# A change to a kernel

A Trainium2 kernel in Tile. Each change is traced through the code before it is run; then its result is given, and at the end why.

## The inputs

The reference program's inputs, by name, type and shape:

~~~text
L0_attn_x: float32 [1, 2048, 256]
L0_attn_W_qkv: float32 [256, 768]
L0_attn_W_o: float32 [256, 256]
L0_ffn_w_gate_up: float32 [2048, 256]
L0_ffn_w_proj: float32 [256, 1024]
L1_attn_Wq: float32 [256, 256]
L1_attn_bq: float32 [256]
L1_attn_Wk: float32 [256, 256]
L1_attn_bk: float32 [256]
L1_attn_Wv: float32 [256, 256]
L1_attn_bv: float32 [256]
L1_attn_Wo: float32 [256, 256]
L1_attn_bo: float32 [256]
L1_ffn_w_gate: float32 [256, 1024]
L1_ffn_w_up: float32 [256, 1024]
L1_ffn_w_down: float32 [1024, 256]
~~~

## The kernel

This version passes the check below. Parts that the changes do not touch are left out, as marked.

~~~python
from collections import deque
from contextlib import ExitStack
import ml_dtypes
import numpy as np
import concourse.bass as bass
import concourse.tile as tile
from concourse import mybir
from concourse._compat import with_exitstack
from concourse.masks import make_identity
F32 = mybir.dt.float32
BF16 = mybir.dt.bfloat16
AF = mybir.ActivationFunctionType
# ... lines 13 to 15 left out
P = 128
S = 2048
E = 256
DC = E // P
H = 16
D = E // H
SLOT = 32
G = 4
F = 1024
FC = F // P
# ... lines 26 to 31 stand in the diff
@with_exitstack
def macaron_kernel(ctx: ExitStack, tc: tile.TileContext, a, out):
    nc = tc.nc
    cpool = ctx.enter_context(tc.tile_pool(name="const", bufs=1))
    wpool = ctx.enter_context(tc.tile_pool(name="weights", bufs=1))
    xpool = ctx.enter_context(tc.tile_pool(name="x", bufs=1))
    ps2 = ctx.enter_context(tc.tile_pool(name="ps2", bufs=2, space=PSUM))
    ps3 = ctx.enter_context(tc.tile_pool(name="ps3", bufs=3, space=PSUM))
    ps1 = ctx.enter_context(tc.tile_pool(name="ps1", bufs=1, space=PSUM))
    def ps_pair(name):
        return ps2.tile([P, 2, CH], F32, tag="pair", name=name)
    def ps_one(name):
        return ps3.tile([P, CH], F32, tag="one", name=name)
    def ps_acc(name):
        return ps1.tile([P, CH], F32, tag="acc", name=name)
# ... lines 47 to 56 left out
    xs = [xpool.tile([P, DC, CH], F32, tag=f"x{c}", name=f"x{c}") for c in range(NCH)]
    xns = [xpool.tile([P, DC, CH], F32, tag=f"xn{c}", name=f"xn{c}") for c in range(NCH)]
# ... lines 59 to 62 left out
    ident = cpool.tile([P, P], F32, name="ident")
# ... lines 64 to 76 left out
    ones_m = cpool.tile([P, P], F32, name="ones_m")
    nc.vector.memset(ones_m, 1.0)
    eps_ln = cpool.tile([P, 1], F32, name="eps_ln")
    nc.vector.memset(eps_ln, 1e-5)
    eps_rms = cpool.tile([P, 1], F32, name="eps_rms")
    nc.vector.memset(eps_rms, 4 * float(np.finfo(np.float32).eps))
    lpool = ctx.enter_context(tc.tile_pool(name="ln", bufs=1))
    ffn0_scope = ExitStack()
    w0pool = ffn0_scope.enter_context(tc.tile_pool(name="weights0", bufs=1, side="right"))
    wgu0 = w0pool.tile([P, DC, 2 * F], F32, name="wgu0")
    wp0 = w0pool.tile([P, FC, E], F32, name="wp0")
    slope4 = w0pool.tile([P, H], F32, name="slope4")
# ... lines 89 to 91 left out
    block_of = w0pool.tile([P, P], BF16, name="block_of")
    later_block = w0pool.tile([P, P], BF16, name="later_block")
    raw_scope = ExitStack()
    rp = raw_scope.enter_context(tc.tile_pool(name="quant_raw", bufs=6))
    qp = raw_scope.enter_context(tc.tile_pool(name="quant", bufs=3))
    def quantize(i):
        if i < 4 * DC:
            n, dc = (0, 2, 1, 3)[i // DC], i % DC
            raw = rp.tile([P, 512], F32, tag="raw", name=f"raw{i}")
            nc.sync.dma_start(
                out=raw, in_=a["w_gu0"][dc * P : (dc + 1) * P, n * 512 : (n + 1) * 512]
            )
            dst = wgu0[:, dc, n * 512 : (n + 1) * 512]
        else:
            n = i - 4 * DC
            raw = rp.tile([P, 2, E], F32, tag="raw", name=f"raw{i}")
            nc.sync.dma_start(
                out=raw,
                in_=a["w_p0"][n * 2 * P : (n + 1) * 2 * P, :].rearrange("(fc p) d -> p fc d", p=P),
            )
            raw = raw.rearrange("p f d -> p (f d)")
            dst = wp0[:, 2 * n : 2 * n + 2, :].rearrange("p f d -> p (f d)")
        wb = qp.tile([P, 512], BF16, tag="wb", name=f"wb{i}")
        nc.vector.tensor_copy(wb, raw)
        aw = qp.tile([P, 512], BF16, tag="aw", name=f"aw{i}")
# ... lines 117 to 122 stand in the diff
        sc = qp.tile([P, 512], BF16, tag="sc", name=f"sc{i}")
        nc.vector.tensor_scalar(sc, ps, 1.0 / 64.0, 1e-8, ALU.mult, ALU.max)
        big = qp.tile([P, 512], BF16, tag="big", name=f"big{i}")
        nc.vector.scalar_tensor_tensor(big, sc, 257.0 / 512.0, aw, ALU.mult, ALU.is_lt)
        q = qp.tile([P, 512], BF16, tag="q", name=f"q{i}")
        nc.vector.tensor_tensor(q, big, sg, ALU.mult)
        wh = qp.tile([P, 512], BF16, tag="wh", name=f"wh{i}")
        nc.vector.tensor_tensor(wh, q, sc, ALU.mult)
# ... lines 131 to 137 stand in the diff
        wqkv = wpool.tile([P, DC, 3 * E], F32, tag="wqkv", name=f"wqkv{layer}")
        nc.sync.dma_start(out=wqkv, in_=a[f"w_qkv{layer}"].rearrange("(dc p) f -> p dc f", p=P))
        wo = wpool.tile([P, G // 2, E], F32, tag="wo", name=f"wo{layer}")
        nc.sync.dma_start(out=wo, in_=a[f"w_o{layer}"].rearrange("(q p) d -> p q d", p=P))
        return wqkv, wo
# ... lines 143 to 154 stand in the diff
            x, xn = xs[c], xns[c]
            s = lpool.tile([P, CH], F32, tag="s", bufs=2, name=f"s_{name}")
            nc.gpsimd.tensor_tensor(s, x[:, 0, :], x[:, 1, :], ALU.add)
            yield
            pm = ps_one(f"pm_{name}")
            nc.tensor.matmul(pm, lhsT=mean_m, rhs=s, start=True, stop=True)
            xc = lpool.tile([P, DC, CH], F32, tag="xc", name=f"xc_{name}")
            nc.vector.tensor_tensor(
                xc, x, pm.unsqueeze(1).to_broadcast([P, DC, CH]), ALU.subtract
            )
            nc.scalar.activation(xn, xc, AF.Square)
            v = lpool.tile([P, CH], F32, tag="s", bufs=2, name=f"v_{name}")
            nc.gpsimd.tensor_tensor(v, xn[:, 0, :], xn[:, 1, :], ALU.add)
# ... lines 168 to 178 stand in the diff
    def gate_up(xn, wgu, f, name):
        pg = ps_pair(f"pg_{name}")
        for half in range(2):
            for dc in range(DC):
                nc.tensor.matmul(
                    pg[:, half, :],
                    lhsT=wgu[:, dc, half * F + f * P : half * F + (f + 1) * P],
                    rhs=xn[:, dc, :],
                    start=dc == 0,
# ... lines 188 to 196 stand in the diff
                rhs=h[:, f, :],
# ... lines 198 to 204 stand in the diff
        nc.scalar.activation(sl, pg[:, 0, :], AF.Silu)
        nc.vector.tensor_tensor(to, sl, pg[:, 1, :], ALU.mult)
    def steps0(c, h, hp, name):
        ss = hp.tile([P, CH], F32, tag="ss", bufs=2, name=f"ss_{name}")
        for f in range(FC):
            member(xns[c], wgu0, f, h[:, f, :], hp, name)
            if f == 0:
                nc.gpsimd.tensor_tensor(ss, h[:, f, :], h[:, f, :], ALU.mult)
            else:
                sq = hp.tile([P, CH], F32, tag="sq", bufs=2, name=f"sq_{name}_{f}")
                nc.scalar.activation(sq, h[:, f, :], AF.Square)
                nc.gpsimd.tensor_tensor(ss, ss, sq, ALU.add)
            yield
        return ss
# ... lines 219 to 230 stand in the diff
            yield
    def steps1(c, h, hp, name, sparse):
        for q in range(FC // 4):
            hr = hp.tile([P, 4, CH], F32, tag="hr", bufs=2, name=f"hr_{name}_{q}")
            for r in range(4):
                member(xns[c], w1[0], 4 * q + r, hr[:, r, :], hp, name)
                if r == 3:
                    sparse.append(sparsify(h[:, 4 * q : 4 * q + 4, :], hr, hp, f"{name}_{q}"))
                yield
    def sparsify(h, hr, hp, name):
        ab = hp.tile([P, 4, CH], F32, tag="ab", bufs=1, name=f"ab_{name}")
        nc.scalar.activation(ab, hr, AF.Abs)
        ge = hp.tile([P, 6, CH], BF16, tag="ge", bufs=2, name=f"ge_{name}")
        at = 0
        for m in range(3):
# ... lines 246 to 252 left out
            at += n
            if m == 0:
                yield
        ct = hp.tile([P, 4, CH], BF16, tag="ct", bufs=2, name=f"ct_{name}")
        nc.gpsimd.tensor_tensor(ct[:, 0, :], ge[:, 0, :], ge[:, 1, :], ALU.add)
        nc.gpsimd.tensor_tensor(ct[:, 0, :], ct[:, 0, :], ge[:, 2, :], ALU.add)
        nc.gpsimd.tensor_tensor(ct[:, 1, :], ge[:, 0, :], ge[:, 3, :], ALU.subtract)
        nc.gpsimd.tensor_tensor(ct[:, 1, :], ct[:, 1, :], ge[:, 4, :], ALU.subtract)
        yield
        nc.vector.tensor_tensor(ct[:, 2:4, :], ge[:, 1:3, :], ge[:, 3:5, :], ALU.add)
        nc.vector.tensor_tensor(ct[:, 2, :], ct[:, 2, :], ge[:, 5, :], ALU.subtract)
        nc.vector.tensor_tensor(ct[:, 3, :], ct[:, 3, :], ge[:, 5, :], ALU.add)
        bounds = ((2.0, ALU.is_ge), (-1.0, ALU.is_le), (0.0, ALU.is_le), (1.0, ALU.is_le))
# ... lines 266 to 332 stand in the diff
        VW = D + 1
        with ExitStack() as st:
            kv = st.enter_context(tc.tile_pool(name=f"kv{layer}", bufs=1))
            ap = st.enter_context(tc.tile_pool(name=f"at{layer}", bufs=2))
            kT = [
                kv.tile([P, G, CH], F32, tag=f"kT{c}", name=f"kT{layer}_{c}") for c in range(NCH)
            ]
            va = [
# ... lines 341 to 446 stand in the diff
                if n not in mxs:
# ... lines 448 to 464 stand in the diff
                    else:
                        junk = ap.tile(
                            [P, CH], BF16, tag="junk", bufs=1, name=f"jk{layer}_{n}_{t}_{hh}"
                        )
                        nc.vector.tensor_tensor_reduce(
                            out=junk[:, 0:w],
                            in0=pq,
                            in1=mask_w[:, CH - w : CH],
                            scale=1.0,
                            scalar=MASK,
                            op0=ALU.add,
# ... lines 476 to 510 stand in the diff
                kc, t = divmod(kb, T)
                lo = t * P if kc == c else 0
# ... lines 513 to 525 stand in the diff
                kc, t = divmod(kb, T)
                lo = t * P if kc == c else 0
# ... lines 528 to 540 stand in the diff
                    for i in range(2):
                        h = 4 * g + 2 * hp + i
                        nc.scalar.activation(
                            pT[:, i, lo:CH],
                            ps[:, i, lo:CH],
                            AF.Exp,
                            bias=alibi[:, h, off : off + 1],
                            scale=0.25,
                        )
                else:
                    nc.scalar.activation(pT[:, :, lo:CH], ps[:, :, lo:CH], AF.Exp, scale=0.25)
                if kc == c:
# ... lines 553 to 562 left out
            def av_part(n, kb, pTs, part):
                c, g = divmod(n, G)
                kc, t = divmod(kb, T)
                lo = t * P if kc == c else 0
# ... lines 567 to 604 left out
            def output(c, dc):
                po = ps_one(f"pwo{layer}_{c}_{dc}")
                for q in range(G // 2):
                    nc.tensor.matmul(
                        po,
                        lhsT=wo[:, q, dc * P : (dc + 1) * P],
                        rhs=zs[c][:, q, :],
                        start=q == 0,
                        stop=q == G // 2 - 1,
                    )
                if layer == 0:
                    nc.vector.tensor_tensor(xs[c][:, dc, :], po, xs[c][:, dc, :], ALU.add)
                else:
                    nc.vector.scalar_tensor_tensor(
# ... lines 619 to 643 stand in the diff
                later.append((now[0] + steps, fn, args))
            def run_due(all_of=False):
                while True:
                    due = [x for x in later if all_of or x[0] <= now[0]]
                    if not due:
# ... lines 649 to 674 stand in the diff
            last = None
            def turned(n):
                if n % 2 == 1:
                    c, q = divmod(n // 2, G // 2)
                    at(2, turn_back, c, q)
# ... lines 680 to 716 stand in the diff
            av_part(*last, 0)
            av_part(*last, 1)
            turned(last[0])
            run_due(all_of=True)
            background.extend(held)
            held.clear()
    def ending(c, stage):
        if stage == "f3":
            nc.sync.dma_start(
                out=out[:, c * CH : (c + 1) * CH].rearrange("(dc p) s -> p dc s", p=P), in_=xs[c]
# ... lines 727 to 740 stand in the diff
    for t, k in (
        (slope4, "slope4"), (base4, "base4"), (alibi, "alibi"), (jcol, "jcol"),
        (block_of, "block_of"), (later_block, "later_block"),
    ):
# ... lines 745 to 751 stand in the diff
    w1pool = ctx.enter_context(tc.tile_pool(name="weights1", bufs=1))
    wgu1 = w1pool.tile([P, DC, 2 * F], F32, name="wgu1")
    nc.sync.dma_start(out=wgu1, in_=a["w_gu1"].rearrange("(dc p) f -> p dc f", p=P))
    wd1 = w1pool.tile([P, FC, E], F32, name="wd1")
    nc.sync.dma_start(out=wd1, in_=a["w_d1"].rearrange("(fc p) d -> p fc d", p=P))
# ... lines 757 to 770 stand in the diff
    base = (np.arange(NCH) * CH + CH // 2).astype(f32)
    p = np.arange(P)[:, None, None]
    off = np.arange(T * NCH)[None, None, :]
    rel = (p + P * (off - (NCH - 1) * T) - CH // 2).astype(f32)
    theta = np.power(10000.0, -(np.arange(0, D, 2) / D)).astype(f32).repeat(2)
    angles = np.arange(S, dtype=f32)[:, None] * theta[None, :]
    sign = np.tile(np.array([-1.0, 1.0], f32), D // 2)
    b = np.arange(P)[:, None] % SLOT
    block = np.arange(P)[None, :] // SLOT
    block_of = (b == block).astype(ml_dtypes.bfloat16)
    later_block = np.where((b > block) & (b < P // SLOT), f32(MASK), f32(0))
    def by_tile(v):
        return np.ascontiguousarray(v.reshape(S // P, P, D).transpose(1, 0, 2))
    return {
        "block_of": block_of,
        "later_block": later_block.astype(ml_dtypes.bfloat16),
        "slope4": np.tile(4 * slopes, (P, 1)),
        "base4": np.tile((4 * slopes)[None, :] * base[:, None], (P, 1, 1)),
# ... lines 789 to 795 left out
def kernel(**inputs):
# ... lines 797 to 800 left out
    v = {k: np.asarray(x) for k, x in inputs.items()}
    def grouped(w):
        return w.reshape(FC // 4, P, 4, -1).transpose(0, 2, 1, 3).reshape(F, -1)
    arrays = {
        "xT": v["L0_attn_x"][0].T,
        "w_gu0": v["L0_ffn_w_gate_up"].T,
        "w_p0": v["L0_ffn_w_proj"].T,
        "w_qkv0": v["L0_attn_W_qkv"],
        "w_o0": _pairs(v["L0_attn_W_o"]),
        "w_gu1": np.concatenate(
            [grouped(v["L1_ffn_w_gate"].T).T, grouped(v["L1_ffn_w_up"].T).T], axis=1
        ),
        "w_d1": grouped(v["L1_ffn_w_down"]),
# ... lines 814 to 820 stand in the diff
    arrays.update(_constants())
    arrays = {f"in_{k}": np.ascontiguousarray(x) for k, x in arrays.items()}
    nc = _bacc.Bacc("TRN2", target_bir_lowering=False, num_devices=1)
    args = {
        k[3:]: nc.dram_tensor(k, x.shape, _mybir.dt.from_np(x.dtype), kind="ExternalInput").ap()
        for k, x in arrays.items()
    }
    out = nc.dram_tensor("out_dram", (E, S), F32, kind="ExternalOutput").ap()
# ... lines 829 to 831 left out
    return np.ascontiguousarray(r.results[0]["out_dram"].T)[None]
~~~

## The check

Each version is built for the chip and then run in the instruction-level simulator with its race detector on. The run must end, and the outputs must be finite and agree with the reference within bounds. A version can fail by a data race, a semaphore race, a deadlock, NaN or inf, wrong values, a read of memory that it has not written, or a refusal by the build. The simulator fills memory that was never written with NaN and refuses most reads of bytes that still belong to an earlier tile. Tile gives a tile its slot at its first write; tiles of one tag take their slots in the order in which the code first writes them, while other ready work may be reordered; a deadlock over slots is found when the kernel is built. The race detector takes semaphore waits and drains, with what follows from them, as order. Queue order serves between TensorE's matmuls and transposes, except in the row-tile case below; on another engine it does not order a compute instruction's write after an earlier compute instruction's read, whatever the distance. It also counts as data races, when nothing orders them, two engines on one PSUM bank and 32-partition quadrant, reads included; two matmuls from different row tiles of one tiling mode into one bank and quadrant; and two Pool instructions in which different Q7 cores both read or both write the same 16 partitions, the cores being counted from each operand's start partition. A wait on an engine's compute instruction covers its earlier compute instructions. Most reads of SBUF or PSUM bytes last written under another tensor's name are refused, padding included.

## Change 1, to the kernel above

~~~diff
--- before.py
+++ after.py
@@ -26,6 +26,8 @@
 CH = 512
 NCH = S // CH
 T = CH // P
+ORDER = (1, 2, 3, 0)
+HALF = 64
 MASK = -1.0e30
 RB = D
 RM = D + 1
@@ -117,6 +119,7 @@
         nc.scalar.activation(aw, wb, AF.Abs)
         sg = qp.tile([P, 512], BF16, tag="sg", name=f"sg{i}")
         nc.scalar.activation(sg, wb, AF.Sign)
+        yield
         ps = ps_one(f"psq{i}")
         nc.tensor.matmul(ps, lhsT=half_m, rhs=aw, start=True, stop=True)
         yield
@@ -131,7 +134,7 @@
         df = qp.tile([P, 512], BF16, tag="df", name=f"df{i}")
         nc.vector.tensor_tensor(df, wh, wb, ALU.subtract)
         wq = qp.tile([P, 512], BF16, tag="wq", name=f"wq{i}")
-        nc.vector.tensor_tensor(wq, wb, df, ALU.add)
+        nc.gpsimd.tensor_tensor(wq, wb, df, ALU.add)
         nc.scalar.copy(dst, wq)
         yield
     def load_attn(layer):
@@ -143,12 +146,28 @@
     background = deque()
     held = deque()
     pending = [0] * NCH
+    def draw(work):
+        while work and next(work[0], "end") == "end":
+            work.popleft()
     def pull():
-        if background and next(background[0], "end") == "end":
-            background.popleft()
+        draw(background)
     def ready(c):
         while pending[c]:
             pull()
+    def root(ps, eps, scale, name):
+        tt = lpool.tile([P, CH // SLOT, SLOT], F32, tag="tt", name=f"tt_{name}")
+        nc.vector.transpose(tt.rearrange("p b s -> p (b s)"), ps)
+        r = lpool.tile([P, CH // SLOT], F32, tag="r", bufs=2, name=f"r_{name}")
+        nc.scalar.activation(r, tt[:, :, 0], AF.Sqrt, bias=eps, scale=scale)
+        return r
+    def spread(r, name):
+        nc.vector.reciprocal(r, r)
+        sd = lpool.tile([P, CH], F32, tag="sd", bufs=2, name=f"sd_{name}")
+        nc.vector.transpose(
+            sd.rearrange("p (b s) -> p b s", s=SLOT),
+            r.unsqueeze(2).to_broadcast([P, CH // SLOT, SLOT]),
+        )
+        return sd
     def layernorm(c, name):
         pending[c] += 1
         def pieces():
@@ -168,11 +187,11 @@
             yield
             pv = ps_one(f"pv_{name}")
             nc.tensor.matmul(pv, lhsT=mean_m, rhs=v, start=True, stop=True)
-            sd = lpool.tile([P, CH], F32, tag="s", bufs=2, name=f"sd_{name}")
-            nc.scalar.activation(sd, pv, AF.Sqrt, bias=eps_ln)
-            nc.vector.reciprocal(sd, sd)
+            r = root(pv, eps_ln, 1.0, f"ln_{name}")
             yield
-            nc.vector.tensor_tensor(xn, xc, sd.unsqueeze(1).to_broadcast([P, DC, CH]), ALU.mult)
+            sd = spread(r, f"ln_{name}")
+            for dc in range(DC):
+                nc.gpsimd.tensor_tensor(xn[:, dc, :], xc[:, dc, :], sd, ALU.mult)
             pending[c] -= 1
             yield
         return pieces()
@@ -188,9 +207,8 @@
                     stop=dc == DC - 1,
                 )
         return pg
-    def down(h, w, dc, name):
-        po = ps_one(f"po_{name}_{dc}")
-        for f in range(FC):
+    def down(po, h, w, dc, fs):
+        for f in fs:
             nc.tensor.matmul(
                 po,
                 lhsT=w[:, f, dc * P : (dc + 1) * P],
@@ -198,7 +216,6 @@
                 start=f == 0,
                 stop=f == FC - 1,
             )
-        return po
     def member(xn, wgu, f, to, hp, name):
         pg = gate_up(xn, wgu, f, f"{name}_{f}")
         sl = hp.tile([P, CH], F32, tag="sl", bufs=2, name=f"sl_{name}_{f}")
@@ -219,12 +236,13 @@
     def tail0(c, h, ss, hp, name):
         pss = ps_one(f"pss_{name}")
         nc.tensor.matmul(pss, lhsT=ones_m, rhs=ss, start=True, stop=True)
-        inv = hp.tile([P, CH], F32, tag="inv", name=f"inv_{name}")
-        nc.scalar.activation(inv, pss, AF.Sqrt, bias=eps_rms, scale=4.0 / F)
-        nc.vector.reciprocal(inv, inv)
+        r = root(pss, eps_rms, 4.0 / F, f"rms_{name}")
+        yield
+        inv = spread(r, f"rms_{name}")
         yield
         for dc in range(DC):
-            po = down(h, wp0, dc, name)
+            po = ps_one(f"po_{name}_{dc}")
+            down(po, h, wp0, dc, range(FC))
             y = hp.tile([P, CH], F32, tag="y", bufs=2, name=f"y_{name}_{dc}")
             nc.vector.tensor_tensor(y, po, inv, ALU.mult)
             nc.gpsimd.tensor_tensor(xs[c][:, dc, :], y, xs[c][:, dc, :], ALU.add)
@@ -266,67 +284,58 @@
         for r in (2, 3, 0, 1):
             bound, op = bounds[r]
             nc.vector.scalar_tensor_tensor(h[:, r, :], ct[:, r, :], bound, hr[:, r, :], op, ALU.mult)
-            if r == 3:
+            if r == 2:
                 yield
         yield
-    def tail1(c, h, name):
-        yield
-        for dc in range(DC):
-            po = down(h, w1[1], dc, name)
-            nc.vector.scalar_tensor_tensor(
-                xs[c][:, dc, :], po, 0.5, xs[c][:, dc, :], ALU.mult, ALU.add
-            )
-            yield
+    def tail1(c, h, name, at_end):
+        pos = [ps_acc(f"po_{name}_0"), ps_one(f"po_{name}_1")]
+        for fs in (range(FC // 2), range(FC // 2, FC)) if at_end else (range(FC),):
+            for dc in range(DC):
+                down(pos[dc], h, w1[1], dc, fs)
+                if fs[-1] == FC - 1:
+                    nc.vector.scalar_tensor_tensor(
+                        xs[c][:, dc, :], pos[dc], 0.5, xs[c][:, dc, :], ALU.mult, ALU.add
+                    )
+                yield
     def feed_forwards(stages):
         with tc.tile_pool(name=f"ffn_{stages[0][1]}", bufs=1) as hp:
             tail = None
-            for s, (kind, stage) in enumerate(stages):
-                when = (0, 1, 3) if kind == 0 else (0, 2, 4)
-                for c in range(NCH):
+            sparse = deque()
+            for s, (kind, stage, order) in enumerate(stages):
+                for c in order:
                     ready(c)
                     name = f"{stage}_{c}"
                     h = hp.tile([P, FC, CH], F32, tag="h", bufs=2, name=f"h_{name}")
-                    sparse = deque()
                     if kind == 0:
                         work = steps0(c, h, hp, name)
                     else:
                         work = steps1(c, h, hp, name, sparse)
                     for f in range(FC):
                         next(work)
-                        if tail:
-                            if f in tail[0]:
-                                next(tail[1])
+                        draw(sparse)
+                        if tail and f in tail[0]:
+                            next(tail[1])
                             if f == tail[0][-1]:
                                 tail[2]()
                                 tail = None
-                        for k in range(2):
-                            if sparse and next(sparse[0], "end") == "end":
-                                sparse.popleft()
-                        if quants:
-                            for k in range(2):
-                                next(quants[0])
-                            quants.popleft()
+                        quantize_on()
                         pull()
-                        if len(background) > 1 and not sparse:
-                            pull()
-                    if kind == 0:
-                        try:
-                            next(work)
-                        except StopIteration as end:
-                            rest = tail0(c, h, end.value, hp, name)
-                    else:
-                        rest = tail1(c, h, name)
-                    for p in sparse:
-                        for _ in p:
-                            pass
                     def done(c=c, s=s):
                         if s == len(stages) - 1:
                             ending(c, stages[s][1])
                         else:
                             background.append(layernorm(c, f"{stages[s + 1][1]}_{c}"))
-                    tail = (when, rest, done)
-            for _ in tail[1]:
-                pass
+                    if kind == 0:
+                        try:
+                            next(work)
+                        except StopIteration as end:
+                            tail = ((0, 1, 2, 4), tail0(c, h, end.value, hp, name), done)
+                    else:
+                        last = s == len(stages) - 1 and c == order[-1]
+                        tail = ((4, 5), tail1(c, h, name, last), done)
+            for k, _ in enumerate(tail[1]):
+                while k == 1 and sparse:
+                    draw(sparse)
             tail[2]()
     def attention(layer, following):
         wqkv, wo = attn_w[layer]
@@ -341,106 +350,119 @@
                 kv.tile([P, T, H * VW + SLOT - VW], F32, tag=f"va{c}", name=f"va{layer}_{c}")
                 for c in range(NCH)
             ]
-            qtok = [
-                kv.tile([P, T, H, SLOT], F32, tag=f"qt{i}", name=f"qt{layer}_{i}") for i in range(2)
+            qtok = [kv.tile([P, H, SLOT], F32, tag=f"qt{i}", name=f"qt{layer}_{i}") for i in range(2)]
+            ktok = [kv.tile([P, H, SLOT], F32, tag=f"kt{i}", name=f"kt{layer}_{i}") for i in range(2)]
+            more_q = [
+                kv.tile([P, T, 4, SLOT], F32, tag=f"mq{i}", name=f"mq{layer}_{i}") for i in range(2)
             ]
-            ktok = [kv.tile([P, H, SLOT], F32, tag=f"kt{i}", name=f"kt{layer}_{i}") for i in range(2)]
+            for i in range(2):
+                nc.gpsimd.memset(ktok[i], 0.0)
+                nc.gpsimd.memset(ktok[i][:, :, RM : RM + 1], 1.0)
+            nc.gpsimd.memset(va[0], 1.0)
             for i in range(2):
                 nc.gpsimd.memset(qtok[i], 0.0)
-                nc.gpsimd.memset(ktok[i], 0.0)
-                nc.gpsimd.memset(ktok[i][:, :, RM : RM + 1], 1.0)
-            for c in range(NCH):
-                nc.gpsimd.memset(va[c], 1.0)
+                if layer == 0:
+                    nc.gpsimd.tensor_copy(qtok[i][:, :, RB], slope4)
+            nc.gpsimd.memset(va[1], 1.0)
+            for i in range(2):
+                nc.gpsimd.memset(more_q[i], 0.0)
+            nc.gpsimd.memset(va[2], 1.0)
+            nc.gpsimd.memset(va[3], 1.0)
             acc = ps_acc(f"pav{layer}")
             qTs = {}
             qMs = {}
             zts = {}
             zs = {}
-            def prep(c):
-                xn = xns[c]
-                qt = qtok[c % 2]
-                qT = ap.tile([P, G, CH], F32, tag="qT", bufs=2, name=f"qT{layer}_{c}")
-                qTs[c] = qT
-                nc.gpsimd.memset(qt[:, :, :, RM : RM + 1], 0.0)
-                if layer == 0:
-                    for t in range(T):
-                        nc.gpsimd.tensor_copy(qt[:, t, :, RB], slope4)
+            def project(c, t, lo, hi):
+                pp = ps_one(f"pp{layer}_{c}_{t}_{lo}")[:, 0 : hi - lo]
+                for dc in range(DC):
+                    nc.tensor.matmul(
+                        pp,
+                        lhsT=xns[c][:, dc, t * P : (t + 1) * P],
+                        rhs=wqkv[:, dc, lo:hi],
+                        start=dc == 0,
+                        stop=dc == DC - 1,
+                    )
+                return pp
+            def rotate(pp, lo, tt, to, name):
+                raw = ap.tile([P, H, D], F32, tag="rr", bufs=2, name=f"rr{name}")
+                nc.vector.tensor_tensor(
+                    raw,
+                    pp.rearrange("p (h d) -> p h d", d=D),
+                    b_qkv[:, lo : lo + E].rearrange("p (h d) -> p h d", d=D),
+                    ALU.add,
+                )
+                turned = ap.tile([P, H, D], F32, tag="rs", bufs=1, name=f"rs{name}")
+                for o in range(2):
+                    nc.gpsimd.tensor_tensor(
+                        turned[:, :, o::2],
+                        raw[:, :, 1 - o :: 2],
+                        sin_t[:, tt, o::2].unsqueeze(1).to_broadcast([P, H, D // 2]),
+                        ALU.mult,
+                    )
+                nc.vector.tensor_tensor(
+                    raw, raw, cos_t[:, tt, :].unsqueeze(1).to_broadcast([P, H, D]), ALU.mult
+                )
+                nc.gpsimd.tensor_tensor(to, raw, turned, ALU.add)
+            def turn(tok, to, name):
+                pt = ps_one(f"pt{name}").rearrange("p (g s) -> p g s", g=G)
+                for g in range(G):
+                    nc.tensor.transpose(
+                        pt[:, g, :],
+                        tok[:, 4 * g : 4 * g + 4, :].rearrange("p h s -> p (h s)"),
+                        ident,
+                    )
+                nc.scalar.copy(to, pt)
+            def prep_kv(c):
+                ready(c)
                 for t in range(T):
                     tt = c * T + t
                     kt = ktok[tt % 2]
-                    def project(lo, hi):
-                        pp = ps_one(f"pp{layer}_{tt}_{lo}")[:, 0 : hi - lo]
-                        for dc in range(DC):
-                            nc.tensor.matmul(
-                                pp,
-                                lhsT=xn[:, dc, t * P : (t + 1) * P],
-                                rhs=wqkv[:, dc, lo:hi],
-                                start=dc == 0,
-                                stop=layer == 0 and dc == DC - 1,
-                            )
-                        if layer == 1:
-                            nc.tensor.matmul(
-                                pp,
-                                lhsT=ones_m[0:1, :],
-                                rhs=b_qkv[:, lo:hi],
-                                start=False,
-                                stop=True,
-                            )
-                        return pp
-                    qk = project(0, 2 * E).rearrange("p (h d) -> p h d", d=D)
+                    pp = project(c, t, E, 3 * E)
+                    vs = va[c][:, t, 0 : H * VW].rearrange("p (h d) -> p h d", d=VW)[:, :, 0:D]
+                    pv = pp[:, E : 2 * E].rearrange("p (h d) -> p h d", d=D)
                     if layer == 0:
                         nc.gpsimd.tensor_copy(
                             kt[:, :, RB], jcol[:, tt : tt + 1].to_broadcast([P, H])
                         )
-                        nc.scalar.copy(qt[:, t, :, 0:D], qk[:, 0:H, :])
-                        nc.scalar.copy(kt[:, :, 0:D], qk[:, H : 2 * H, :])
+                        nc.scalar.copy(
+                            kt[:, :, 0:D], pp[:, 0:E].rearrange("p (h d) -> p h d", d=D)
+                        )
+                        nc.scalar.copy(vs, pv)
                     else:
-                        direct = ap.tile([P, 2 * H, D], F32, tag="rc", bufs=1, name=f"rc{tt}")
+                        rotate(pp[:, 0:E], E, tt, kt[:, :, 0:D], f"k{tt}")
                         nc.vector.tensor_tensor(
-                            direct,
-                            qk,
-                            cos_t[:, tt, :].unsqueeze(1).to_broadcast([P, 2 * H, D]),
-                            ALU.mult,
-                        )
-                        turned = ap.tile([P, 2 * H, D], F32, tag="rs", bufs=1, name=f"rs{tt}")
-                        for o in range(2):
-                            nc.vector.tensor_tensor(
-                                turned[:, :, o::2],
-                                qk[:, :, 1 - o :: 2],
-                                sin_t[:, tt, o::2].unsqueeze(1).to_broadcast([P, 2 * H, D // 2]),
-                                ALU.mult,
-                            )
-                        nc.gpsimd.tensor_tensor(
-                            kt[:, :, 0:D], direct[:, H:, :], turned[:, H:, :], ALU.add
-                        )
-                        nc.gpsimd.tensor_tensor(
-                            qt[:, t, :, 0:D], direct[:, 0:H, :], turned[:, 0:H, :], ALU.add
+                            vs,
+                            pv,
+                            b_qkv[:, 2 * E :].rearrange("p (h d) -> p h d", d=D),
+                            ALU.add,
                         )
                     yield
-                    pv = project(2 * E, 3 * E)
-                    nc.scalar.copy(
-                        va[c][:, t, 0 : H * VW].rearrange("p (h d) -> p h d", d=VW)[:, :, 0:D],
-                        pv.rearrange("p (h d) -> p h d", d=D),
-                    )
+                    if t > 0:
+                        turn(ktok[(tt - 1) % 2], kT[c][:, :, (t - 1) * P : t * P], f"k{layer}_{tt - 1}")
+                        yield
+                turn(kt, kT[c][:, :, (T - 1) * P :], f"k{layer}_{tt}")
+                done.add(("kv", c))
+                yield
+            def prep_q(c):
+                ready(c)
+                qT = ap.tile([P, G, CH], F32, tag="qT", bufs=2, name=f"qT{layer}_{c}")
+                qTs[c] = qT
+                for t in range(T):
+                    tt = c * T + t
+                    qt = qtok[tt % 2]
+                    pp = project(c, t, 0, E)
+                    if layer == 0:
+                        nc.scalar.copy(qt[:, :, 0:D], pp.rearrange("p (h d) -> p h d", d=D))
+                    else:
+                        rotate(pp, 0, tt, qt[:, :, 0:D], f"q{tt}")
                     yield
-                    pt = ps_one(f"ptk{layer}_{tt}").rearrange("p (g s) -> p g s", g=G)
-                    for g in range(G):
-                        nc.tensor.transpose(
-                            pt[:, g, :],
-                            kt[:, 4 * g : 4 * g + 4, :].rearrange("p h s -> p (h s)"),
-                            ident,
-                        )
-                    nc.scalar.copy(kT[c][:, :, t * P : (t + 1) * P], pt)
-                    yield
-                    pt = ps_one(f"ptq{layer}_{tt}").rearrange("p (g s) -> p g s", g=G)
-                    for g in range(G):
-                        nc.tensor.transpose(
-                            pt[:, g, :],
-                            qt[:, t, 4 * g : 4 * g + 4, :].rearrange("p h s -> p (h s)"),
-                            ident,
-                        )
-                    nc.scalar.copy(qT[:, :, t * P : (t + 1) * P], pt)
-                    yield
+                    if t > 0:
+                        turn(qtok[(tt - 1) % 2], qT[:, :, (t - 1) * P : t * P], f"q{layer}_{tt - 1}")
+                        yield
+                turn(qt, qT[:, :, (T - 1) * P :], f"q{layer}_{tt}")
+                done.add(("q", c))
+                yield
             mxs = {}
             def mx_unit(n, t, kc, slots):
                 c, g = divmod(n, G)
@@ -448,17 +470,17 @@
                     mxs[n] = ap.tile([P, T, 4, NCH], F32, tag="mx", name=f"mx{layer}_{n}")
                 mx = mxs[n]
                 w = (t + 1) * P if kc == c else CH
-                pqs = []
                 for hh in slots:
                     r0 = hh * SLOT
                     pq = ps_one(f"pq{layer}_{n}_{t}_{kc}_{hh}")[:, 0:w]
-                    nc.tensor.matmul(
-                        pq,
-                        lhsT=qTs[c][r0 : r0 + SLOT, g, t * P : (t + 1) * P],
-                        rhs=kT[kc][r0 : r0 + SLOT, g, 0:w],
-                        start=True,
-                        stop=True,
-                    )
+                    for m in range(0, P, HALF):
+                        nc.tensor.matmul(
+                            pq[m : m + HALF, :],
+                            lhsT=qTs[c][r0 : r0 + SLOT, g, t * P + m : t * P + m + HALF],
+                            rhs=kT[kc][r0 : r0 + SLOT, g, 0:w],
+                            start=True,
+                            stop=True,
+                        )
                     to = mx[:, t, hh, kc : kc + 1]
                     if kc < c:
                         nc.vector.tensor_reduce(to, pq, AX.X, ALU.max)
@@ -476,35 +498,41 @@
                             op1=ALU.max,
                             accum_out=to,
                         )
-            def mx_end(n):
+            def mx_end(n, k):
                 c, g = divmod(n, G)
                 hs = slice(4 * g, 4 * g + 4)
-                qt = qtok[c % 2]
+                mq = more_q[k % 2]
                 neg = ap.tile([P, T, 4], F32, tag="neg", name=f"neg{layer}_{n}")
                 nc.vector.tensor_reduce(
                     neg, mxs.pop(n)[:, :, :, 0 : c + 1], AX.X, ALU.max, negate=True
                 )
                 if layer == 0:
                     nc.gpsimd.tensor_tensor(
-                        qt[:, :, hs, RM],
+                        mq[:, :, :, RM],
                         neg,
                         base4[:, c, hs].unsqueeze(1).to_broadcast([P, T, 4]),
                         ALU.add,
                     )
-                    nc.gpsimd.memset(qt[:, :, hs, RB : RB + 1], 0.0)
+                    nc.gpsimd.tensor_scalar(
+                        mq[:, :, :, RB],
+                        slope4[:, hs].unsqueeze(1).to_broadcast([P, T, 4]),
+                        -1.0,
+                        None,
+                        ALU.mult,
+                    )
                 else:
-                    nc.gpsimd.tensor_copy(qt[:, :, hs, RM], neg)
-            def mx_turn(n):
+                    nc.gpsimd.tensor_copy(mq[:, :, :, RM], neg)
+            def mx_turn(n, k):
                 c, g = divmod(n, G)
                 pt = ps_one(f"ptm{layer}_{n}")
                 for t in range(T):
                     nc.tensor.transpose(
                         pt[:, t * P : (t + 1) * P],
-                        qtok[c % 2][:, t, 4 * g : 4 * g + 4, :].rearrange("p h s -> p (h s)"),
+                        more_q[k % 2][:, t, :, :].rearrange("p h s -> p (h s)"),
                         ident,
                     )
-                qM = ap.tile([P, CH], F32, tag="qM", bufs=3, name=f"qM{layer}_{n}")
-                nc.scalar.copy(qM, pt)
+                qM = ap.tile([P, CH], F32, tag="qM", bufs=2, name=f"qM{layer}_{n}")
+                nc.vector.tensor_tensor(qM, pt, qTs[c][:, g, :], ALU.add)
                 qMs[n] = qM
             def st_pair(n, kb, hp):
                 c, g = divmod(n, G)
@@ -513,13 +541,14 @@
                 ps = ps_pair(f"pst{layer}_{n}_{kb}_{hp}")
                 for i in range(2):
                     r0 = (2 * hp + i) * SLOT
-                    nc.tensor.matmul(
-                        ps[:, i, lo:CH],
-                        lhsT=kT[kc][r0 : r0 + SLOT, g, t * P : (t + 1) * P],
-                        rhs=qMs[n][r0 : r0 + SLOT, lo:CH],
-                        start=True,
-                        stop=not (layer == 0 and kc == c),
-                    )
+                    for m in range(0, P, HALF):
+                        nc.tensor.matmul(
+                            ps[m : m + HALF, i, lo:CH],
+                            lhsT=kT[kc][r0 : r0 + SLOT, g, t * P + m : t * P + m + HALF],
+                            rhs=qMs[n][r0 : r0 + SLOT, lo:CH],
+                            start=True,
+                            stop=not (layer == 0 and kc == c),
+                        )
                 return ps
             def exp_pair(n, kb, hp, ps):
                 c, g = divmod(n, G)
@@ -528,13 +557,14 @@
                 if layer == 0 and kc == c:
                     for i in range(2):
                         r0 = (2 * hp + i) * SLOT
-                        nc.tensor.matmul(
-                            ps[:, i, lo : lo + P],
-                            lhsT=block_of[r0 : r0 + SLOT, :],
-                            rhs=later_block[r0 : r0 + SLOT, :],
-                            start=False,
-                            stop=True,
-                        )
+                        for m in range(0, P, HALF):
+                            nc.tensor.matmul(
+                                ps[m : m + HALF, i, lo : lo + P],
+                                lhsT=block_of[r0 : r0 + SLOT, m : m + HALF],
+                                rhs=later_block[r0 : r0 + SLOT, :],
+                                start=False,
+                                stop=True,
+                            )
                 pT = ap.tile([P, 2, CH], F32, tag="pT", bufs=5, name=f"pT{layer}_{n}_{kb}_{hp}")
                 if layer == 0:
                     off = kb - c * T + (NCH - 1) * T
@@ -619,25 +649,34 @@
                         xs[c][:, dc, :], po, b_o[:, dc : dc + 1], xs[c][:, dc, :], ALU.add, ALU.add
                     )
                 if dc == DC - 1:
-                    (held if c else background).append(layernorm(c, f"{following}_{c}"))
-            NG = NCH * G
+                    (background if c == ORDER[0] else held).append(
+                        layernorm(c, f"{following}_{c}")
+                    )
+            groups = [c * G + g for c in ORDER for g in range(G)]
+            slots = []
+            first = []
+            for n in groups:
+                first.append(len(slots))
+                slots += [(n, kb) for kb in range((n // G + 1) * T)]
             LEAD = 3
-            mx_list = []
-            mx_cum = []
-            for n in range(NG):
-                c = n // G
-                mx_list += [(n, t, kc) for t in range(T) for kc in range(c + 1)]
-                mx_cum.append(len(mx_list))
-            at_list = []
-            at_cum = []
-            for n in range(NG):
-                at_cum.append(len(at_list))
-                at_list += [(n, kb) for kb in range((n // G + 1) * T)]
-            knots = [max(a - LEAD, -1) + 1e-6 * n for n, a in enumerate(at_cum)]
-            def target(i):
-                if i >= knots[-1]:
-                    return mx_cum[-1]
-                return int(np.interp(i, knots, mx_cum))
+            maxima = {}
+            def put(slot, k, t, kc):
+                maxima.setdefault(max(slot, -1), []).append((groups[k], k, t, kc))
+            c0 = ORDER[0]
+            for kc in range(c0):
+                for t in range(T):
+                    put(-1, 0, t, kc)
+            for t in range(T):
+                put(-1, 0, t, c0)
+            for k in range(1, len(groups)):
+                c = groups[k] // G
+                at0, width = first[k - 1] - LEAD, first[k] - first[k - 1]
+                for j, t in enumerate((2, 1, 0)):
+                    put(at0 + j, k, t, c)
+                full = [(t, kc) for kc in range(c) for t in range(T)]
+                for j, (t, kc) in enumerate(full):
+                    put(at0 + LEAD + j * (width - T) // len(full), k, t, kc)
+                put(at0 + width - 1, k, 3, c)
             later = []
             now = [0]
             def at(steps, fn, *args):
@@ -649,26 +688,35 @@
                         return
                     later.remove(due[0])
                     due[0][1](*due[0][2])
-            prepared = {}
-            def drain(c):
-                while c in prepared:
-                    if next(prepared[c], "end") == "end":
-                        del prepared[c]
-            pos = [0]
-            def mx_next(slots):
-                n, t, kc = mx_list[pos[0]]
-                drain(n // G)
-                mx_unit(n, t, kc, slots)
-                if 3 in slots:
-                    pos[0] += 1
-                    if pos[0] == mx_cum[n]:
-                        mx_end(n)
-                        at(1, mx_turn, n)
-            ready(0)
-            prepared[0] = prep(0)
-            drain(0)
-            while pos[0] < target(-1):
-                mx_next((0, 1, 2, 3))
+            done = set()
+            preps = deque()
+            def step():
+                draw(preps)
+            def need(*what):
+                while what not in done:
+                    assert preps, what
+                    step()
+            left = {}
+            for units in maxima.values():
+                for u in units:
+                    left[u[0]] = left.get(u[0], 0) + 1
+            def mx_next(unit, heads):
+                n, k, t, kc = unit
+                need("q", n // G)
+                need("kv", kc)
+                mx_unit(n, t, kc, heads)
+                if 3 in heads:
+                    left[n] -= 1
+                    if not left[n]:
+                        mx_end(n, k)
+                        at(1, mx_turn, n, k)
+            preps.extend((prep_kv(0), prep_q(c0)))
+            need("q", c0)
+            preps.extend(prep_kv(c) for c in range(1, c0 + 1))
+            for unit in maxima[-1]:
+                step()
+                step()
+                mx_next(unit, (0, 1, 2, 3))
                 pull()
                 now[0] += 1
                 run_due()
@@ -680,37 +728,38 @@
                     if q == G // 2 - 1:
                         for dc in range(DC):
                             at(3 + dc, output, c, dc)
-            for i, (n, kb) in enumerate(at_list):
-                c, g = divmod(n, G)
-                if g == 0 and kb == 0 and c + 1 < NCH:
-                    ready(c + 1)
-                    prepared[c + 1] = prep(c + 1)
+            for i, (n, kb) in enumerate(slots):
+                c = n // G
+                if kb == 0 and n % G == 0:
+                    j = ORDER.index(c) + 1
+                    if j < NCH:
+                        if ORDER[j] > c:
+                            preps.append(prep_kv(ORDER[j]))
+                        preps.append(prep_q(ORDER[j]))
                 if n not in qMs:
                     run_due(all_of=True)
-                more = target(i) - pos[0]
-                rate = -(-16 // (3 * (c + 1) * T))
+                units = maxima.get(i, [])
                 pTs = [None, None]
                 ps = st_pair(n, kb, 1)
-                if more > 0:
-                    mx_next((0, 1))
+                if units:
+                    mx_next(units[0], (0, 1))
                 pTs[1] = exp_pair(n, kb, 1, ps)
                 if last:
                     av_part(*last, 0)
                 ps = st_pair(n, kb, 0)
-                if more > 0:
-                    mx_next((2, 3))
+                if units:
+                    mx_next(units[0], (2, 3))
                 pTs[0] = exp_pair(n, kb, 0, ps)
                 if last:
                     av_part(*last, 1)
                     if last[0] != n:
                         turned(last[0])
-                for _ in range(more - 1):
-                    mx_next((0, 1, 2, 3))
+                for unit in units[1:]:
+                    mx_next(unit, (0, 1, 2, 3))
                 run_due()
-                for _ in range(rate):
-                    if c + 1 in prepared and next(prepared[c + 1], "end") == "end":
-                        del prepared[c + 1]
-                if c + 1 not in prepared:
+                if preps and (c == c0 or i % 2):
+                    step()
+                else:
                     pull()
                 last = (n, kb, pTs)
                 now[0] += 1
@@ -727,14 +776,26 @@
             )
         else:
             background.append(layernorm(c, f"after_{stage}_{c}"))
+    def quantizer():
+        tiles = [quantize(i) for i in range(6 * DC)]
+        next(tiles[0])
+        next(tiles[1])
+        next(tiles[0])
+        for i, q in enumerate(tiles):
+            next(q)
+            if i + 1 < len(tiles):
+                next(tiles[i + 1])
+            if i + 2 < len(tiles):
+                next(tiles[i + 2])
+            yield
+    quants = quantizer()
+    def quantize_on():
+        next(quants, None)
     load_x(0, nc.scalar)
-    first = layernorm(0, "f0_0")
-    quants = deque(quantize(i) for i in range(6 * DC))
+    begin = layernorm(0, "f0_0")
     for k in range(4):
-        q = quants.popleft()
-        next(q)
-        next(first)
-        next(q)
+        next(begin)
+        next(quants)
     for c in range(1, NCH):
         load_x(c, nc.scalar)
         background.append(layernorm(c, f"f0_{c}"))
@@ -745,7 +806,7 @@
         nc.gpsimd.dma_start(out=t, in_=a[k])
     attn_w = {0: load_attn(0)}
     w1 = None
-    feed_forwards([(0, "f0")])
+    feed_forwards([(0, "f0", range(NCH))])
     raw_scope.close()
     attention(0, "f1")
     attn_w[1] = load_attn(1)
@@ -757,14 +818,14 @@
     w1 = (wgu1, wd1)
     cos_t = w1pool.tile([P, S // P, D], F32, name="cos_t")
     sin_t = w1pool.tile([P, S // P, D], F32, name="sin_t")
-    b_qkv = w1pool.tile([1, 3 * E], F32, name="b_qkv")
+    b_qkv = w1pool.tile([P, 3 * E], F32, name="b_qkv")
     b_o = w1pool.tile([P, DC], F32, name="b_o")
     for t, k in ((cos_t, "cos"), (sin_t, "sin"), (b_qkv, "b_qkv1"), (b_o, "b_o1")):
         nc.sync.dma_start(out=t, in_=a[k])
-    feed_forwards([(0, "f1"), (1, "f2")])
+    feed_forwards([(0, "f1", ORDER), (1, "f2", (ORDER[0], ORDER[-1], *ORDER[1:-1]))])
     ffn0_scope.close()
     attention(1, "f3")
-    feed_forwards([(1, "f3")])
+    feed_forwards([(1, "f3", ORDER)])
 def _constants():
     f32 = np.float32
     slopes = (2.0 ** (-8.0 / np.arange(1, H + 1))).astype(f32)
@@ -814,7 +875,9 @@
         "w_qkv1": np.concatenate(
             [v["L1_attn_Wq"].T, v["L1_attn_Wk"].T, v["L1_attn_Wv"].T], axis=1
         ),
-        "b_qkv1": np.concatenate([v["L1_attn_bq"], v["L1_attn_bk"], v["L1_attn_bv"]])[None, :],
+        "b_qkv1": np.tile(
+            np.concatenate([v["L1_attn_bq"], v["L1_attn_bk"], v["L1_attn_bv"]]), (P, 1)
+        ),
         "w_o1": _pairs(v["L1_attn_Wo"].T),
         "b_o1": v["L1_attn_bo"].reshape(DC, P).T,
     }
~~~

### Trace

1. Hunks in order.
- ORDER (1,2,3,0) and HALF are new names.
- `quantize` gains a yield before its matmul, and `wq` moves to GpSimd.
- `draw`, `root` and `spread` are new, with `lpool` tags tt, r and sd.
- `layernorm` and `tail0` take their root through them.
- `down` now receives `po` and a range `fs`.
- The `sparsify` yield moves from r==3 to r==2.
- `tail1` uses the acc bank plus one ps_one tile.
- `feed_forwards` takes an order and shares one `sparse` deque.
- `attention`: smaller `qtok`, new `more_q`, prep split into `prep_kv`/`prep_q`, matmul outputs in 64-partition halves, `qM` with bufs=2, a new maxima schedule.
- `quantizer`, `b_qkv` as [P, 768], new stage orders.

2. Quantizer. Are weights written before `gate_up` reads them? Each tile has three pieces. The prologue gives tile 0 two and tile 1 one. Trip i finishes tile i, runs piece 2 of i+1 and piece 1 of i+2. Four `next(quants)` finish tiles 0–3: column blocks n=0 and n=2, which serve f=0..3. Trips f=0..3 finish tiles 4–7 (n=1, 3) before f=4 reads them; tiles 8–11 (`wp0`) end at f=7, before `tail0` reads them in chunk 1 at f=2. qp holds 3 buffers, and tile i is finished before i+2 starts. `psq` is held across one trip; other ps_one tiles there are consumed in their own piece, so three slots suffice. `begin` has four yields and gets four nexts, leaving `pending[0]` at 0.

3. `root`/`spread`. The matmul result is equal on all partitions (`ones_m` plainly; the fill of `mean_m` is left out, though its use as a mean implies it). The 32×32 block transpose gives tt[p,b,s] = ps[s of the quadrant, 32b + p%32], so `tt[:, :, 0]` holds column 32b + p%32. `r` is [P,16]. Transposing its broadcast gives sd[p, 32b+s] = r[s,b], the value of column 32b+s. The algebra returns the same vector. VectorE may read PSUM with one input, and the Trainium skill's VectorE page describes the transpose as 32×32 blocks, which is the form needed. It does not say whether the zero-step broadcast input is accepted; a source access pattern that repeats elements violates no stated rule, and this stays a small risk.

4. Slots of sd and r. `inv` lives from f=1 to f=4. Pulls at f=1,2,3 meet at most one layernorm `spread`, which frees its sd in the same piece. Two buffers hold. At most one layernorm r and one rms r are outstanding.

5. `tail0` yields at root, spread, dc=0 and dc=1: four, matching (0,1,2,4). `tail1` yields twice, matching (4,5), or four times at the end.

6. Does `tail1` read unsparsified h? The q=0 generator starts at f=3; its fourth draw at f=6 completes h[0:4]. q=1 starts at f=7 (the loop in `draw` pops the ended one and steps the next) and is complete at f=2 of the next chunk. The tail reads at f=4. On the last chunk, k=0 and k=1 run fs 0..3 only, already written; `while k == 1 and sparse` then drains before fs 4..7. The two groups are in separate banks, `start=f == 0` once each. Slots of h: c+2 is first written at f=5 of its own chunk, after the tail of c. hr q0 of the next chunk takes a buffer finished at f=6.

7. Stage order. f2 runs (1,0,2,3). `ready(0)` comes after f1_0's tail ran inside f2_1 and its `done` queued the layernorm at f=4, so the pull loop terminates.

8. Space at f1/f2, bytes per partition: x and xn 32768; weights 8192; weights0 about 26500; weights1 about 29730; ln 4096+4096+2048+128+4096 = 14464; ffn (sl, ss, sq, y 16384, h 32768, hr 16384, ab 8192, ge 12288, ct 8192) 94208. The sum is about 205860 of about 212,800. That leaves some 7000 for const; the printed members take about 1100, the rest are left out. The two [P,P] matrices add at most 1024 and a CH-wide mask 2048 in F32. It appears to fit, not provably.

9. Attention maxima. c0=1: slot -1 holds 8 units of k=0, then t=2,1,0 of k=1 (at0=-3, clamped). k=1's full units fall in slots 0..3, t=3 in slot 4; group 1 starts at slot 8. Middle, first group of c=2: width 8, eight full units two per slot over four slots. Last, c=0: no full units, t=3 at first[k]-4. Each group's units end before the next group's begin, so two mx tiles and `left` are right. All kc ≤ c columns are written before `mx_end` reduces them.

10. Who writes kT, va and qT first? `need("q", ...)` and `need("kv", kc)` step preps until done. At chunk 1, kv(2) and q(2) are queued; at 2, kv(3) and q(3); at 3, only q(0), kv(0) being done. The assert cannot fire. `ktok`/`qtok` of tile tt-1 is turned before tt+1 overwrites it, and Tile orders the WAR.

11. `more_q`: memset zero, RM = neg, RB = -slope4 in layer 0. `qM` = transpose + qT: qT carries RB = slope4 and RM = 0, so RB cancels to 0 and RM is neg, as the removed memset gave. One PSUM input. With qM bufs=2, k+2's turn falls inside group k+1, after group k's scores; no slot cycle.

12. Half matmuls. K=32 at r0, output at partition 0 or 64. Within one bank r0 is constant: each hh has its own pq, each i its own bank, and the mask matmul uses the same r0. Do the halves clear each other's bits? The Trainium skill's PSUM page bounds the clearing to the quadrants written, so no. Reused banks pass through a reader's release.

13. `rotate`: pp[:,0:256] viewed as 16×16 plus bias of the same shape; `turned` reads raw on GpSimd in SBUF only before the in-place cosine, ordered by Tile. `b_qkv` is tiled to 128 rows on the host, matching the new shape. All GpSimd operands start at partition 0.

14. Held layernorms: only chunk 1's goes to background during attention, after its q and k were projected; `prep_q(0)` precedes `output(0)`, so `ready(0)` does not spin.

15. Weighing: no certain fault is found. The riskiest new access is the last chunk's split `down`, closed by `while k == 1 and sparse`. The remaining risks are a build refusal over space or over the broadcast transpose. The forecast is a pass.

Verdict before the run: it passes the check (chance of passing: 80 in 100).

### Result

The version passed the check. It also gave the right result on a Trainium2 chip.

## Why change 1 passed

A near version deadlocked:

~~~text
DeadlockException: Deadlock detected!
Tile hr_f2_2_0_10077 (needed by I-10085, InstTensorTensor from kernel.py::221) is waiting for a slot of tag 'hr' of pool 'ffn_f1' (bufs=2); all of that tag's slots are held by hr_f2_0_0_9942, hr_f2_0_1_9993.
Tile pg_f2_2_2_10102 (needed by I-10103, InstMatmult from kernel.py::200) is waiting for a slot of tag 'pair' of pool 'ps2' (bufs=2); all of that tag's slots are held by pg_f2_2_0_10078, pg_f2_2_1_10094.
If the tiles on a line above must be live at the same time, raise bufs= for their tag or give some of them another tag.
  line 893, in kernel: with _tile.TileContext(nc) as tc:
~~~

From that version to this one:

~~~diff
--- before.py
+++ after.py
@@ -147,7 +147,9 @@
     held = deque()
     pending = [0] * NCH
+    def draw(work):
+        while work and next(work[0], "end") == "end":
+            work.popleft()
     def pull():
-        while background and next(background[0], "end") == "end":
-            background.popleft()
+        draw(background)
     def ready(c):
         while pending[c]:
@@ -311,6 +313,5 @@
                     for f in range(FC):
                         next(work)
-                        if sparse and next(sparse[0], "end") == "end":
-                            sparse.popleft()
+                        draw(sparse)
                         if tail and f in tail[0]:
                             next(tail[1])
@@ -335,6 +336,5 @@
             for k, _ in enumerate(tail[1]):
                 while k == 1 and sparse:
-                    if next(sparse[0], "end") == "end":
-                        sparse.popleft()
+                    draw(sparse)
             tail[2]()
     def attention(layer, following):
@@ -692,6 +692,5 @@
             preps = deque()
             def step():
-                while preps and next(preps[0], "end") == "end":
-                    preps.popleft()
+                draw(preps)
             def need(*what):
                 while what not in done:
~~~

The `sparsify` pace is where this most easily breaks. One generator needs four draws to emit its last reads of `hr` and a fifth to report its end. Each chunk of kind 1 has eight draws and two generators, so ten draws would be too many. `draw(sparse)` loops: it pops the ended generator and steps the next one in the same call, so each costs four. Half 0 is then complete at f=6 and half 1 at f=2 of the next chunk, before the chunk's second `hr` tile is first written at f=4.

The near version used `if sparse and next(sparse[0], "end") == "end":`, which spends a whole draw on the end. With f2's order 1, 0, 2, 3, chunk 1's halves take f=3..7 and f=0..4 of chunk 0. Chunk 0's first half then gets only three draws (f=5, 6, 7), and its second half none. At f=0 of chunk 2, `member` writes `hr_f2_2_0` before the draw, while `hr_f2_0_0` and `hr_f2_0_1` still await reads coded later: exactly the holders in the message. The stalled multiply likely keeps the `pair` tiles held too. Why the scheduler could not move those reads ahead is not shown. `pull` and `step` already looped, so only the sparse draw differs in effect.

The trace in hindsight. The forecast was right. Step 6 decided it: "the loop in `draw` pops the ended one and steps the next" is the protecting line, and its f=6 and f=2 recount correctly. It followed only the first `hr` half of the next chunk to its slot; the second, written at f=4 over a half finished at f=2, went untested. Step 15 named the last chunk's drain as riskiest; the near version broke earlier, at chunk 2.

Step 11 leaves out `base4`, which layer 0 adds to `neg` in RM in both versions. The pass settles the doubts in step 3 (transpose of a broadcast) and step 8 (space); step 3 rested on the left-out fill of `mean_m`, step 8 on left-out const tiles.

To carry over. When a generator's work is spread over loop trips against a fixed number of tile slots, count the draws per generator, the one that only reports the end included, against the trips available, and check that the last read is coded before the first write that reuses the slot.
